# A change to a kernel

A Trainium2 kernel in raw Bass. Each change is traced through the code before it is run; then its result is given, and at the end why.

## The inputs

From the reference program:

~~~python
kernel_name = 'mk_macaron_d1_jaxref_r8_36e828'
_drawn_inputs = setup_inputs
def setup_inputs(seed: int=0):
    np.random.seed(seed)
    _w = jnp.asarray
    def _L0_attn_setup():
        import jax, jax.numpy as jnp
        import numpy as np
        B, N, F, H = (4, 256, 128, 16)
        DH = F // H
        SQRT_D = float(DH) ** 0.5
        key = jax.random.key(seed)
        k1, k2, k3 = jax.random.split(key, 3)
        x = jax.random.normal(k1, (B, N, F), dtype=jnp.float32)
        W_qkv = jax.random.normal(k2, (F, F), dtype=jnp.float32) * (1.0 / np.sqrt(F))
        W_o = jax.random.normal(k3, (F, F), dtype=jnp.float32) * (1.0 / np.sqrt(F))
        return {'x': x, 'W_qkv': W_qkv, 'W_o': W_o}
    _L0_attn_in = _L0_attn_setup()
    def _L0_ffn_setup():
        import jax, jax.numpy as jnp
        import numpy as np
        D, H, E, K = (128, 512, 8, 2)
        B, T = (2, 256)
        def _layernorm(x, g, b, eps=1e-05):
            mu = jnp.mean(x, axis=-1, keepdims=True)
            var = jnp.mean(jnp.square(x - mu), axis=-1, keepdims=True)
            return (x - mu) * jax.lax.rsqrt(var + eps) * g + b
        def _expert(x, g, b, W1, b1, W2, b2, Wo, bo):
            x = _layernorm(x, g, b)
            x1 = x @ W1 + b1
            x2 = jnp.clip(x @ W2 + b2, -20.0, 20.0)
            hidden = jnp.clip(x1 * (x2 * jax.nn.sigmoid(x2)), -10000.0, 10000.0)
            return jnp.clip(hidden @ Wo + bo, -10000.0, 10000.0)
        key = jax.random.key(seed)
        ks = jax.random.split(key, 6)
        s = 0.02
        return {'x': jax.random.normal(ks[0], (B, T, D), jnp.float32), 'ln_g': jnp.ones((D,), jnp.float32), 'ln_b': jnp.zeros((D,), jnp.float32), 'router_w': jax.random.normal(ks[1], (D, E), jnp.float32) * s, 'eg': jnp.ones((E, D), jnp.float32), 'eb': jnp.zeros((E, D), jnp.float32), 'W1': jax.random.normal(ks[2], (E, D, H), jnp.float32) * s, 'b1': jnp.zeros((E, H), jnp.float32), 'W2': jax.random.normal(ks[3], (E, D, H), jnp.float32) * s, 'b2': jnp.zeros((E, H), jnp.float32), 'Wo': jax.random.normal(ks[4], (E, H, D), jnp.float32) * s, 'bo': jnp.zeros((E, D), jnp.float32)}
    _L0_ffn_in = _L0_ffn_setup()
    _d = {'L0_attn_x': _L0_attn_in['x'], 'L0_attn_W_qkv': _L0_attn_in['W_qkv'], 'L0_attn_W_o': _L0_attn_in['W_o'], 'L0_ffn_ln_g': _L0_ffn_in['ln_g'], 'L0_ffn_ln_b': _L0_ffn_in['ln_b'], 'L0_ffn_router_w': _L0_ffn_in['router_w'], 'L0_ffn_eg': _L0_ffn_in['eg'], 'L0_ffn_eb': _L0_ffn_in['eb'], 'L0_ffn_W1': _L0_ffn_in['W1'], 'L0_ffn_b1': _L0_ffn_in['b1'], 'L0_ffn_W2': _L0_ffn_in['W2'], 'L0_ffn_b2': _L0_ffn_in['b2'], 'L0_ffn_Wo': _L0_ffn_in['Wo'], 'L0_ffn_bo': _L0_ffn_in['bo']}
    _x0 = _d['L0_attn_x']
    _d['L0_attn_x'] = jax.random.normal(jax.random.fold_in(jax.random.key(seed), 1), (4, 1024, 128), dtype=_x0.dtype)
    del _x0
    return _d
def setup_inputs(seed=0):
    import zlib
    import numpy as np
    out = dict(_drawn_inputs(seed))
    spreads = {'L0_ffn_ln_g': (1.0, 0.6),
     'L0_ffn_ln_b': (0.0, 0.441),
     'L0_ffn_eg': (1.0, 0.6),
     'L0_ffn_eb': (0.0, 0.8),
     'L0_ffn_b1': (0.0, 0.8),
     'L0_ffn_b2': (0.0, 0.8),
     'L0_ffn_bo': (0.0, 0.1)}
    factors = {'L0_ffn_W1': 6.827, 'L0_ffn_W2': 6.864, 'L0_ffn_Wo': 6.298}
    for name, (base, spread) in spreads.items():
        noise = np.random.default_rng([zlib.crc32(name.encode()), seed]).standard_normal(out[name].shape)
        drawn = base * np.exp(spread * noise) if base else spread * noise
        out[name] = jnp.asarray(drawn.astype(out[name].dtype))
    for name, factor in factors.items():
        out[name] = (out[name] * factor).astype(out[name].dtype)
    return out
~~~

## The kernel

This version passes the check below. Parts that the changes do not touch are left out, as marked.

~~~python
import concourse.bass as bass
from concourse import mybir
from contextlib import ExitStack
F32 = mybir.dt.float32
BF16 = mybir.dt.bfloat16
I32 = mybir.dt.int32
ALU = mybir.AluOpType
ACT = mybir.ActivationFunctionType
AX = mybir.AxisListType
class Tally:
    def __init__(self, sem):
        self.sem, self.value = sem, 0
# ... lines 13 to 15 left out
class Banks:
    def __init__(self, banks, filled, emptied):
        self.banks, self.filled, self.by_act = banks, filled, emptied
        self.place = {}
    def plan(self, name):
        assert name not in self.place, name
        self.place[name] = len(self.place)
    def bank(self, name):
        return self.banks[self.place[name] % len(self.banks)]
    def full(self, name):
        return self.filled, self.place[name] + 1
    def emptied(self, name):
        return self.by_act, self.place[name] + 1
    def empty_before(self, name):
# ... lines 30 to 35 stand in the diff
    E, D, H = w1.shape
    HEADS = 16
    DH = F // HEADS
    SCALE = 1.0 / float(DH) ** 0.5
    EPS = 1e-5
    TOPK = 2
    HC = H // P
    BT = N // P
# ... lines 44 to 50 left out
    GATE, GOES, ROW = F, F + 1, F + 2
# ... lines 52 to 54 left out
    BLOCKS = (TOPK * TOKENS - E) // BLOCK + E
    SLOTS = 6
# ... lines 57 to 70 stand in the diff
    HT = HALF // P
    OPERANDS = 3
    VS = P // TEAM
    VW = VS // 2
    PROBS = 2 * TEAM
    UNITS = 2 * BT
    UNIT = TEAM
    TURN = UNITS * UNIT
    NSCORES = NTEAM * TURN
    V, G, S, TE, Q = nc.vector, nc.gpsimd, nc.scalar, nc.tensor, nc.sync
    stack = ExitStack()
    with stack:
        def sbuf(name, shape, dt=F32, owner=stack):
            return owner.enter_context(nc.sbuf_tensor(name, shape, dt))
        def semaphore(name):
            return stack.enter_context(nc.semaphore(name))
# ... lines 87 to 91 left out
        identity = sbuf("identity", [P, P])
        before = sbuf("before", [P, P], BF16)
        ones = sbuf("ones", [P, P], BF16)
        earlier = sbuf("earlier", [P, E, E])
# ... lines 96 to 111 left out
        wqkv_t = sbuf("wqkv_t", [P, P])
        wo_t = sbuf("wo_t", [P, P])
        class RouteSet:
            def __init__(self, k, owner):
                def buf(name, shape, dt=F32):
                    return sbuf(f"{name}{k}", shape, dt, owner)
                self.stats = buf("stats", [P, BT, 6])
                self.mean_var = buf("mean_var", [P, BT, 2])
                self.shifted = buf("shifted", [P, BT])
                self.rstd = buf("rstd", [P, BT])
                self.xf = buf("xf", [P, BT, F])
                self.xf_t = buf("xf_t", [P, N])
                self.rows = buf("rows", [P, BT, TOPK, ROW])
                self.logits = buf("logits", [P, BT, E])
                self.ties = buf("ties", [P, BT, E, E])
                self.wins = buf("wins", [P, BT, E, E])
                self.rank = buf("rank", [P, BT, E])
                self.is_top = buf("is_top", [P, TOPK, BT, E])
                self.picked = buf("picked", [P, TOPK, BT, E])
                self.top = buf("top", [P, TOPK, BT])
                self.ratio = buf("ratio", [P, BT])
                self.chosen = buf("chosen", [P, BT, E], BF16)
                self.tallies = buf("tallies", [P, 2, BT, E])
                self.counts = buf("counts", [P, BT + 1, E])
                self.place = buf("place", [P, BT, E])
                self.place_f = buf("place_f", [P, TOPK, BT])
                self.place_i = buf("place_i", [P, TOPK, BT], I32)
                self.by_dve = semaphore(f"route_dve{k}")
                self.by_pool = semaphore(f"route_pool{k}")
# ... lines 141 to 148 stand in the diff
        vec_rows = sbuf("vec_rows", [VEC, P], owner=first)
        vecs = sbuf("vecs", [P, VEC], owner=first)
# ... lines 151 to 169 left out
        CHUNKS, CT = 2 * B, T // (2 * B)
# ... lines 171 to 178 left out
        left = sbuf("att_left", [P, OPERANDS, TEAM, N], BF16, minding)
        right = sbuf("att_right", [P, OPERANDS, TEAM, N], BF16, minding)
        values = sbuf("att_values", [P, 2, BT, HEADS, VW], owner=minding)
        neg_part = sbuf("att_neg_part", [P, 2, 2, TEAM, HT], owner=minding)
# ... lines 183 to 185 left out
        probs = sbuf("att_probs", [P, PROBS, HALF], owner=minding)
        o_t = sbuf("att_o_t", [P, 2, HALF], owner=minding)
# ... lines 188 to 193 left out
        y_dram = [nc.dram_tensor(f"y{k}_dram", [RESULTS + BLOCK, F], F32) for k in range(2)]
        q_dram = nc.dram_tensor("q_parts_dram", [B, HEADS, PARTS, DH, N], BF16)
        ones_dram = nc.dram_tensor("ones_dram", [PARTS, PAIR, N], BF16)
# ... lines 197 to 206 left out
        pool_own = Tally(semaphore("pool_own"))
# ... lines 208 to 226 left out
        last_added = semaphore("last_added")
        mixed_in = semaphore("mixed_in")
# ... lines 229 to 236 stand in the diff
        value_bank_blanked = semaphore("value_bank_blanked")
        prep_dve = semaphore("prepare_dve")
# ... lines 239 to 241 left out
        lefts_in = [semaphore(f"lefts_in{s}") for s in range(OPERANDS)]
        rights_in = [semaphore(f"rights_in{s}") for s in range(OPERANDS)]
        ones_in = [semaphore(f"ones_in{s}") for s in range(OPERANDS)]
        max_out = semaphore("max_parts_out")
        max_in = [semaphore(f"max_in{s}") for s in range(OPERANDS)]
        maxed = semaphore("row_max_scores")
        reduced = semaphore("row_max_reduced")
        max_whole = semaphore("max_of_both_halves")
        max_split = semaphore("max_split")
        valued = semaphore("value_products")
        value_copied = semaphore("value_copied")
        finished = semaphore("team_half_finished")
        x_by_pool = semaphore("attended_x_by_pool")
        x_by_dve = semaphore("attended_x_by_dve")
# ... lines 256 to 262 stand in the diff
            rows = y_dram[k][b * TOPK * N:(b + 1) * TOPK * N, :]
            return rows.rearrange("(p t k) f -> p t k f", p=P, k=TOPK)
# ... lines 265 to 288 left out
        def by_act(job, step):
            return set_of(job).by_act, job[4] * ACT_STEPS + step
        def scattered(job):
            tiles = [j[3] for j in JOBS if set_of(j) is set_of(job) and j[4] < job[4]]
# ... lines 293 to 298 stand in the diff
                yield 4, (job, "turn", 4)
            yield 5, (job, "logits")
            yield 9, (job, "tally")
        for job in JOBS[:B]:
            for _, name in route_fillings(job):
                route_bank[job[1]].plan(name)
        WHOLE = (0, 1)
# ... lines 306 to 310 left out
        HALF_UNITS = PAIR * HT * 2
        MAX_UNITS = 2 * NTEAM * HALF_UNITS
        PLACE_LAG = 10
        MAX_FIRST = HALF_UNITS + PLACE_LAG
        max_upto, done = [], MAX_FIRST
        for slot in range(NSCORES):
            done += slot % 2
            max_upto.append(min(done, MAX_UNITS))
        def max_units(slot):
            return range(max_upto[slot - 1] if slot else MAX_FIRST, max_upto[slot])
        def max_of(n):
            h, n = divmod(n, HALF_UNITS)
# ... lines 323 to 328 stand in the diff
            chores[slot].append((what, which, step, part))
        def plan_parts(slots, what, which, step):
            for k, slot in enumerate(slots):
                plan(slot, what, which, step, (k, len(slots)))
        first_chores = [("place", 0, k, WHOLE) for k in range(3)]
        for n in range(1, PLACINGS):
            slot = next(s for s in range(NSCORES) if max_upto[s] >= min((n + 1) * HALF_UNITS + 2, MAX_UNITS))
            for k in range(3):
                plan(slot, "place", n, k)
        for i in range(NTEAM):
# ... lines 339 to 348 stand in the diff
                plan_parts(range(at + 2, at + 10, 2), "mix", b + 1, 0)
                plan_parts(range(at + 15, at + 31, 4), "prepare", b + 1, 0)
                plan(at + 30, "prepare", b + 1, 1)
                plan_parts(range(at + 34, at + 50, 2), "prepare", b + 1, 2)
                for step, wait in ((3, 52), (5, 55), (7, 58), (9, 61)):
                    plan(at + wait, "prepare", b + 1, step)
                plan_parts(range(at + 66, at + 86, 2), "prepare", b + 1, 11)
                for step, wait in ((12, 86), (13, 88), (15, 91)):
                    plan(at + wait, "prepare", b + 1, step)
            if team == 0 and b:
# ... lines 359 to 368 left out
                plan(at + 188, "route", job, 9)
                plan(at + 192, "route", job, 10)
# ... lines 371 to 377 stand in the diff
        def fillings(what, which):
            if what == "place":
# ... lines 380 to 390 left out
        PREPARED = [("prepare", 0, k, (h, 2)) for k, h in ((0, 0), (1, 0), (0, 1), (1, 1), (2, 0), (2, 1))]
# ... lines 392 to 398 left out
        def plan_banks(what, which, step, part):
# ... lines 400 to 411 stand in the diff
            for step in range(ROUTE_STEPS + APART * (B - 1)):
# ... lines 413 to 546 left out
        def sync_write_parts(b, h):
            Q.wait_ge(split_done, b + 1)
            heads = (slice(0, TEAM), slice(TEAM, HEADS))[h]
            for j in range(PARTS):
                Q.dma_start(q_dram[b, heads, j, :, :],
                            parts[heads.start * DH:heads.stop * DH, j, :]).then_inc(q_out[h], 16)
        def sync_ones(s):
# ... lines 554 to 569 stand in the diff
            Q.wait_ge(q_out[min(team, 1)], 16 * PARTS * (b + 1))
            if i >= OPERANDS:
# ... lines 572 to 594 stand in the diff
            i, g = divmod(n, 2)
            s = i % OPERANDS
# ... lines 597 to 599 left out
            Q.wait_ge(max_out, 16 * (n + 1))
# ... lines 601 to 608 stand in the diff
            G.wait_ge(pool_own.sem, pool_own.up())
        def pool_program():
            G.memset(identity[:, :], 0.0).then_inc(pool_made, 1)
# ... lines 612 to 645 left out
            for slot in range(len(chores)):
                for chore in chores[slot]:
                    pool_chore(*chore)
            pool_experts(1)
        def pool_blank(s):
# ... lines 651 to 658 stand in the diff
            for k in range(1, PARTS):
                pool_settle(G.tensor_tensor(rest, rest, mine[:, k - 1, :], ALU.subtract))
                last = G.tensor_copy(mine[:, k, :], rest)
                if k < PARTS - 1:
                    pool_settle(last)
            last.then_inc(max_split, 1)
# ... lines 665 to 686 left out
        def pool_route(job, step, part=WHOLE):
# ... lines 688 to 781 left out
        def scalar_fold(n):
# ... lines 783 to 786 left out
            elif n <= E:
# ... lines 788 to 790 left out
                S.activation(both, both, ACT.Copy, scale=eg_col[:, e:e + 1]).then_inc(fold_act, 1)
        def scalar_route(job, step, part=WHOLE):
            k_ffn, b, t0, nt, _ = job
            r, side = set_of(job), side_of(job)
            if part[0]:
                return
            if step == 3 or (step == 4 and nt > 4):
# ... lines 798 to 811 stand in the diff
                S.activation(r.ratio[:, 0:nt], r.ratio[:, 0:nt], ACT.Exp).then_inc(r.by_act, 1)
        def scalar_turn(k, i):
# ... lines 814 to 817 left out
            S.copy(block_t[:, n % 2, :], turn_bank[n % 2]).then_inc(turn_copied, 1)
# ... lines 819 to 856 left out
        def scalar_weigh(k, i):
# ... lines 858 to 861 left out
            for r in range(BH):
                last = S.activation(y[:, n % YSETS, r, :], back_bank[n % 2][:, r * P:(r + 1) * P], ACT.Copy,
                                    scale=block_rows[:, s, r, GATE:GATE + 1])
            last.then_inc(weighed, 1)
        def scalar_attention():
            S.wait_ge(combined, HC * BLOCKS)
# ... lines 868 to 891 stand in the diff
                    scalar_chore(*chore)
        def scalar_chore(what, which, step, part):
# ... lines 894 to 897 left out
            elif what == "finish" and step == 0:
                i, half = which
# ... lines 900 to 923 stand in the diff
                if b < 2:
                    S.wait_ge(values_blanked, b + 1)
# ... lines 926 to 932 stand in the diff
            if n:
# ... lines 934 to 940 stand in the diff
            instruction.then_inc(dve_own.sem, 1)
# ... lines 942 to 977 left out
        def vector_route(job, step, part=WHOLE):
# ... lines 979 to 1187 left out
        def vector_last_sums():
            for n in range(CHUNKS):
                b, h = divmod(n, 2)
                rows = batch(b)[:, h * CT:(h + 1) * CT, :]
                V.wait_ge(last_in[n], 16)
                for k in range(TOPK):
                    V.tensor_tensor(rows, rows, last_y[:, n, :, k, :], ALU.add).then_inc(last_added, 1)
                    V.wait_ge(last_added, 2 * n + k + 1)
        def vector_attention():
            V.wait_ge(product, BLOCKS)
# ... lines 1198 to 1214 stand in the diff
                    vector_chore(*chore)
        def vector_row_max(n):
# ... lines 1217 to 1225 stand in the diff
                    V.wait_ge(*att_bank.full(("place", h - 2)))
                V.tensor_tensor(neg_max[:, h % 2, :], neg_part[:, h % 2, 0, :, :].rearrange("p j t -> p (j t)"),
                                neg_part[:, h % 2, 1, :, :].rearrange("p j t -> p (j t)"),
                                ALU.min).then_inc(max_whole, 1)
        def vector_chore(what, which, step, part):
            if what == "route":
                vector_route(which, step, part)
            elif what == "finish" and step == 2:
# ... lines 1234 to 1236 left out
                V.wait_ge(*att_bank.emptied(("finish", which)))
# ... lines 1238 to 1300 left out
        def tensor_fold(n):
# ... lines 1302 to 1305 left out
            elif n <= E:
# ... lines 1307 to 1315 left out
                last.then_inc(fold_pe, 1)
        def tensor_route(job, step, part=WHOLE):
            k_ffn, b, t0, nt, _ = job
            r, side = set_of(job), side_of(job)
# ... lines 1320 to 1330 stand in the diff
                    TE.wait_ge(*by_dve(job, XF))
                if k_ffn == 0 and step == 3:
                    TE.wait_ge(pool_made, 2)
                for t in range(4):
                    last = TE.transpose(turn[:, t * P:(t + 1) * P], r.xf[:, at + t, :], identity[:, :])
                last.then_inc(side.filled, 1)
            elif step == 5:
# ... lines 1338 to 1351 stand in the diff
                          start=True, stop=True).then_inc(side.filled, 1)
        def tensor_turn(k, i):
# ... lines 1354 to 1360 left out
            last.then_inc(turned, 1)
        def tensor_experts(k):
            if k == 0:
                TE.wait_ge(fold_dve, 2)
                for job in JOBS[:B]:
# ... lines 1366 to 1372 stand in the diff
                TE.wait_ge(turn_copied, k * BLOCKS + i + 1)
# ... lines 1374 to 1396 left out
        def tensor_second(k, i):
# ... lines 1398 to 1404 left out
            last.then_inc(product, 1)
        def tensor_turn_back(k, i):
# ... lines 1407 to 1410 left out
            for r in range(BH):
                last = TE.transpose(back_bank[n % 2][:, r * P:(r + 1) * P], y_t[:, n % 2, r * P:(r + 1) * P],
                                    identity[:, :])
            last.then_inc(turned_back, 1)
        def tensor_attention():
            TE.wait_ge(w_att_in, 32)
# ... lines 1417 to 1424 stand in the diff
                tensor_row_max(n)
# ... lines 1426 to 1438 stand in the diff
                for chore in chores[slot]:
                    tensor_chore(*chore)
        def tensor_row_max(n):
            i, g, p, t, keys = max_of(n)
            s = i % OPERANDS
# ... lines 1444 to 1473 stand in the diff
            b, team = divmod(i, TEAMS)
            TE.wait_ge(*att_bank.emptied(("prepare", b, 15)))
            if kt == 0:
                if 2 * i + half:
                    TE.wait_ge(value_copied, 2 * i + half)
# ... lines 1479 to 1486 stand in the diff
            if what == "route":
                tensor_route(which, step, part)
# ... lines 1489 to 1497 stand in the diff
                             identity[:, :]).then_inc(att_bank.filled, 1)
            elif what == "finish" and step == 1:
                i, half = which
                TE.wait_ge(value_copied, 2 * i + half + 1)
                for t in range(HT):
                    last = TE.transpose(side[:, t * P:(t + 1) * P], o_t[:, half, t * P:(t + 1) * P], identity[:, :])
                last.then_inc(att_bank.filled, 1)
            elif what == "rows" and step == 0:
                b, half = which
                TE.wait_ge(finished, 2 * (b * TEAMS + TEAMS - 1) + half + 1)
# ... lines 1508 to 1510 left out
            elif what == "rows" and step == 1:
# ... lines 1512 to 1516 left out
                last.then_inc(att_bank.filled, 1)
            elif what == "prepare" and step in (3, 5):
# ... lines 1519 to 1523 left out
                for t in range(HT):
                    last = TE.transpose(side[:, t * P:(t + 1) * P], xh[:, h * HT + t, :], identity[:, :])
                last.then_inc(att_bank.filled, 1)
# ... lines 1527 to 1533 stand in the diff
                h = (step - 13) // 2
                TE.wait_ge(*att_bank.emptied(("prepare", which, 9)))
                for t in range(HT):
                    at = (h * HT + t) * P
                    last = TE.transpose(side[:, t * P:(t + 1) * P], q_t[:, at:at + P], identity[:, :])
                last.then_inc(att_bank.filled, 1)
# ... lines 1540 to 1573 left out
~~~

## The check

Each version is built for the chip and then run in the instruction-level simulator with its race detector on. The run must end, and the outputs must be finite and agree with the reference within bounds. A version can fail by a data race, a semaphore race, a deadlock, NaN or inf, wrong values, a read of memory that it has not written, or a refusal by the build. The simulator fills memory that was never written with NaN and refuses most reads of bytes that still belong to an earlier tile.

## Change 1, to the kernel above

~~~diff
--- before.py
+++ after.py
@@ -30,6 +30,30 @@
         return self.by_act, self.place[name] + 1 - len(self.banks)
     def first(self, name):
         return self.place[name] < len(self.banks)
+class Ring:
+    def __init__(self, banks, filled, by_act, maxed, reduced):
+        self.banks = banks
+        self.filled, self.by_act, self.maxed, self.reduced = filled, by_act, maxed, reduced
+        self.at, self.number, self.holders = {}, {}, []
+        self.count = {1: 0, 2: 0}
+    def plan(self, name, size=1):
+        assert name not in self.at, name
+        self.at[name] = len(self.holders)
+        self.holders += [name] * size
+        self.count[size] += 1
+        self.number[name] = (size, self.count[size])
+    def bank(self, name, k=0):
+        return (self.at[name] + k) % self.banks
+    def full(self, name):
+        size, n = self.number[name]
+        return (self.filled if size == 1 else self.maxed), n
+    def emptied(self, name):
+        size, n = self.number[name]
+        return (self.by_act if size == 1 else self.reduced), n
+    def empty_before(self, name):
+        first = self.at[name] - self.banks
+        earlier = {self.holders[k] for k in range(first, first + self.number[name][0]) if k >= 0}
+        return [self.emptied(other) for other in sorted(earlier, key=lambda other: self.at[other])]
 def build_macaron(nc, x, w_qkv, w_o, ln_g, ln_b, router_w, eg, eb, w1, b1, w2, b2, wo, bo, out):
     P = 128
     B, N, F = x.shape
@@ -57,14 +81,14 @@
     YSETS = 3
     RESULTS = TOPK * TOKENS
     PARTS = 3
-    ROWS = DH * PARTS * PARTS
-    MAIN = ROWS - DH
-    KLOW = ROWS + PARTS
-    HIGH = P - MAIN
-    LEAST_AT = HIGH - DH
-    MAX_AT = (ROWS, LEAST_AT - PARTS)
+    MAIN = DH * PARTS * PARTS - DH
+    TOP, BOTTOM = slice(0, MAIN), slice(MAIN, P)
+    LEAST_AT = (MAIN - DH, MAIN)
+    MAX_AT = (MAIN - DH - PARTS, MAIN + DH)
     TEAM = 4
     PAIR = 2
+    LOWS, HIGHS = slice(0, PAIR), slice(PAIR, TEAM)
+    HEAD_OF = (0, PAIR, 1, PAIR + 1)
     TEAMS = HEADS // TEAM
     NTEAM = B * TEAMS
     HALF = N // 2
@@ -141,8 +165,10 @@
                 self.by_act = semaphore(f"route_act{k}")
                 self.rows_out = [semaphore(f"rows_out{k}_{j}") for j in range(TOPK)]
         sets = [RouteSet(0, stack)]
-        bank = [stack.enter_context(nc.psum_tensor(f"bank{i}", [P, 512], F32)) for i in range(4)]
-        wide = [stack.enter_context(nc.psum_tensor(f"wide{i}", [P, 1024], F32)) for i in range(2)]
+        psum = stack.enter_context(nc.psum_tensor("psum", [P, 8, 512], F32))
+        bank = [psum[:, i, :] for i in range(8)]
+        wide = [psum[:, i:i + 2, :].rearrange("p k n -> p (k n)") for i in (4, 6)]
+        value_bank = bank[7]
         first = ExitStack()
         sets.extend(RouteSet(k, first) for k in range(1, B))
         VEC = 2 * E + 2 * E * HC + E
@@ -229,8 +255,6 @@
         mixed_first = [semaphore(f"mixed_first{h}") for h in range(2)]
         mixed_added = semaphore("mixed_added")
         w_att_in = semaphore("attention_weights_in")
-        w_att_turned = semaphore("attention_weights_turned")
-        w_att_copied = semaphore("attention_weights_copied")
         ones_out = semaphore("ones_out")
         blanked = semaphore("operands_blanked")
         values_blanked = semaphore("values_blanked")
@@ -256,7 +280,7 @@
         out_written = semaphore("out_written")
         route_bank = [Banks([bank[b]], semaphore(f"route_full{b}"), semaphore(f"route_emptied{b}"))
                       for b in range(B)]
-        att_bank = Banks(bank[0:3], semaphore("bank_full"), semaphore("bank_emptied"))
+        att_bank = Ring(7, semaphore("bank_full"), semaphore("bank_emptied"), maxed, reduced)
         def batch_rows(tensor, b):
             return tensor[b * N:(b + 1) * N, :].rearrange("(p t) f -> p t f", p=P)
         def results(k, b):
@@ -293,6 +317,10 @@
             return 16 * sum(tiles)
         def side_of(job):
             return route_bank[job[1]] if job[0] == 0 else att_bank
+        def ring_bank(name):
+            return bank[att_bank.bank(name)]
+        def bank_of(job, name):
+            return route_bank[job[1]].bank(name) if job[0] == 0 else ring_bank(name)
         def route_fillings(job):
             yield 3, (job, "turn", 0)
             if job[3] > 4:
@@ -323,6 +351,8 @@
             p, n = divmod(n, 2 * HT)
             t, keys = divmod(n, 2)
             return h // 2, h % 2, p, t, keys
+        def max_banks(n):
+            return sorted(att_bank.bank(("max", n), k) for k in range(PAIR))
         PLACINGS = 2 * NTEAM
         chores = [[] for _ in range(NSCORES + 2 * TURN)]
         def plan(slot, what, which, step, part=WHOLE):
@@ -339,10 +369,10 @@
             b, team = divmod(i, TEAMS)
             for half in range(2):
                 at = i * TURN + (half + 1) * BT * UNIT
-                for k, wait in enumerate((1, 4, 7)):
+                for k, wait in enumerate((3, 6, 9)):
                     plan(at + wait, "finish", (i, half), k)
                 if team == TEAMS - 1:
-                    for k, wait in enumerate((12, 14, 16)):
+                    for k, wait in enumerate((14, 16, 18)):
                         plan(at + wait, "rows", (b, half), k)
             at = i * TURN
             if team == 0 and b + 1 < B:
@@ -371,7 +401,7 @@
                 plan_parts(range(at + 195, at + 207, 4), "route", job, 11)
                 plan_parts(range(at + 207, at + 239, 2), "route", job, 12)
         for h in range(2):
-            at = NTEAM * TURN + 18 if h else (NTEAM - 1) * TURN + BT * UNIT + 1 + 16
+            at = NTEAM * TURN + 20 if h else (NTEAM - 1) * TURN + BT * UNIT + 19
             for k in range(ROUTE_STEPS):
                 if k != 4:
                     plan(at + (0, 2, 4, 5, 5, 6, 7, 8, 9, 10, 11, 12, 14)[k], "route", JOBS[2 * B - 1 + h], k)
@@ -400,12 +430,21 @@
             for at, name in fillings(what, which):
                 if at == step and part[0] == 0:
                     att_bank.plan(name)
-        for chore in [*PREPARED, *first_chores]:
+        att_bank.plan("weights")
+        for chore in PREPARED:
             plan_banks(*chore)
-        for slot in range(len(chores)):
+        for n in range(MAX_FIRST):
+            att_bank.plan(("max", n), 2)
+            if n == HALF_UNITS + 1:
+                for chore in first_chores:
+                    plan_banks(*chore)
+        for slot in range(0, len(chores), 2):
             if slot < NSCORES:
                 att_bank.plan(("score", slot))
-            for chore in chores[slot]:
+                att_bank.plan(("score", slot + 1))
+                for n in max_units(slot + 1):
+                    att_bank.plan(("max", n), 2)
+            for chore in chores[slot] + chores[slot + 1]:
                 plan_banks(*chore)
         def skewed():
             APART = 2
@@ -554,16 +593,17 @@
             Q.wait_ge(blanked, s + 1)
             Q.wait_ge(ones_out, 16)
             for side in range(2):
-                at = MAX_AT[side]
-                Q.dma_start(left[at:at + PARTS, s, side * PAIR:(side + 1) * PAIR, :],
-                            ones_dram[:, :, :]).then_inc(ones_in[s], 16)
-        LEFT_LOADS, RIGHT_LOADS = 3 + 4, TEAM * PARTS
-        BLOCK_ROWS = DH * PARTS
+                at, columns = MAX_AT[side], (HIGHS, LOWS)[side]
+                Q.dma_start(left[at:at + PARTS, s, columns, :], ones_dram[:, :, :]).then_inc(ones_in[s], 16)
+        LEFT_LOADS = 2 * (PARTS + 1)
+        RIGHT_LOADS = 2 * (PAIR * PARTS + 1)
         def sync_operands(i):
             sync_operand_lefts(i)
-            for h in range(TEAM):
-                for k in range(PARTS):
-                    Q.dma_start(*right_load(i, h, k)).then_inc(rights_in[i % OPERANDS], 16)
+            for n in range(RIGHT_LOADS):
+                Q.dma_start(*right_load(i, n)).then_inc(rights_in[i % OPERANDS], 16)
+        def team_heads(i, side):
+            b, team = divmod(i, TEAMS)
+            return q_dram[b, team * TEAM + side * PAIR:team * TEAM + (side + 1) * PAIR]
         def sync_operand_lefts(i):
             b, team = divmod(i, TEAMS)
             s = i % OPERANDS
@@ -572,23 +612,28 @@
                 Q.wait_ge(*att_bank.full(("score", (i - OPERANDS + 1) * TURN - 1)))
             else:
                 Q.wait_ge(blanked, s + 1)
-            low = q_dram[b, team * TEAM:team * TEAM + PAIR]
-            high = q_dram[b, team * TEAM + PAIR:(team + 1) * TEAM]
-            for k in range(PARTS):
-                Q.dma_start(left[k * BLOCK_ROWS:(k + 1) * BLOCK_ROWS, s, 0:PAIR, :],
-                            low.rearrange("h j d n -> (j d) h n")).then_inc(lefts_in[s], 16)
-            Q.dma_start(left[LEAST_AT:HIGH, s, PAIR:TEAM, :],
-                        high[:, PARTS - 1].rearrange("h d n -> d h n")).then_inc(lefts_in[s], 16)
-            Q.dma_start(left[HIGH:HIGH + 2 * DH, s, PAIR:TEAM, :],
-                        high[:, 0:2].rearrange("h j d n -> (j d) h n")).then_inc(lefts_in[s], 16)
-            for at in (HIGH + 2 * DH, HIGH + 2 * DH + BLOCK_ROWS):
-                Q.dma_start(left[at:at + BLOCK_ROWS, s, PAIR:TEAM, :],
-                            high.rearrange("h j d n -> (j d) h n")).then_inc(lefts_in[s], 16)
-        def right_load(i, h, k):
-            b, team = divmod(i, TEAMS)
-            at = k * BLOCK_ROWS if h < PAIR else LEAST_AT + (2, 0, 1).index(k) * BLOCK_ROWS
-            return (right[at:at + BLOCK_ROWS, i % OPERANDS, h, :],
-                    q_dram[b, team * TEAM + h, k].unsqueeze(0).to_broadcast([PARTS, DH, N]))
+            for side in range(2):
+                heads, columns = team_heads(i, side), (LOWS, HIGHS)[side]
+                for k in range(PARTS):
+                    kept = PARTS - 1 if k == PARTS - 1 else PARTS
+                    at = side * MAIN + k * PARTS * DH
+                    Q.dma_start(left[at:at + kept * DH, s, columns, :],
+                                heads[:, 0:kept].rearrange("h j d n -> (j d) h n")).then_inc(lefts_in[s], 16)
+                at, others = LEAST_AT[side], (HIGHS, LOWS)[side]
+                Q.dma_start(left[at:at + DH, s, others, :],
+                            heads[:, PARTS - 1].rearrange("h d n -> d h n")).then_inc(lefts_in[s], 16)
+        def right_load(i, n):
+            side, n = divmod(n, PAIR * PARTS + 1)
+            heads, s = team_heads(i, side), i % OPERANDS
+            columns, others = ((LOWS, HIGHS), (HIGHS, LOWS))[side]
+            if n == PAIR * PARTS:
+                at = LEAST_AT[side]
+                return right[at:at + DH, s, others, :], heads[:, PARTS - 1].rearrange("h d n -> d h n")
+            h, k = divmod(n, PARTS)
+            kept = PARTS - 1 if k == PARTS - 1 else PARTS
+            at = side * MAIN + k * PARTS * DH
+            return (right[at:at + kept * DH, s, columns.start + h, :],
+                    heads[h, k].unsqueeze(0).to_broadcast([kept, DH, N]))
         def placed_before(n):
             return sum(m // 2 % OPERANDS == n // 2 % OPERANDS for m in range(n))
         def sync_place(n):
@@ -601,8 +646,8 @@
             if i < OPERANDS:
                 Q.wait_ge(blanked, i + 1)
             for side in range(2):
-                heads = slice(side * PAIR, (side + 1) * PAIR)
-                Q.dma_start(right[MAX_AT[side]:MAX_AT[side] + PARTS, s, heads, g * HALF:(g + 1) * HALF],
+                at, heads, columns = MAX_AT[side], (LOWS, HIGHS)[side], (HIGHS, LOWS)[side]
+                Q.dma_start(right[at:at + PARTS, s, columns, g * HALF:(g + 1) * HALF],
                             max_dram[i, g, :, heads, :]).then_inc(max_in[s], 16)
         def pool_settle(instruction):
             instruction.then_inc(pool_own.sem, 1)
@@ -651,8 +696,10 @@
             if s < 2:
                 pool_settle(G.memset(values[:, s, :, :, :], 0.0))
                 G.memset(values[:, s, :, :, DH:DH + 1], 1.0).then_inc(values_blanked, 1)
-            G.memset(left[0:HIGH, s, PAIR:TEAM, :], 0.0)
-            G.memset(right[0:HIGH, s, PAIR:TEAM, :], 0.0).then_inc(blanked, 1)
+            for rows, columns in ((TOP, HIGHS), (BOTTOM, LOWS)):
+                G.memset(left[rows, s, columns, :], 0.0)
+                last = G.memset(right[rows, s, columns, :], 0.0)
+            last.then_inc(blanked, 1)
         def pool_place(n):
             mine, rest = max_parts[:, n % 2, :, :], max_rest[:, :]
             G.wait_ge(*att_bank.emptied(("place", n)))
@@ -798,14 +845,14 @@
                 at = 4 * (step - 3)
                 name = (job, "turn", at)
                 S.wait_ge(*side.full(name))
-                S.copy(r.xf_t[:, at * P:(at + 4) * P], side.bank(name)[:, :]).then_inc(side.by_act, 1)
+                S.copy(r.xf_t[:, at * P:(at + 4) * P], bank_of(job, name)[:, :]).then_inc(side.by_act, 1)
             elif step == 5:
                 S.wait_ge(*side.full((job, "logits")))
-                S.copy(r.logits[:, 0:nt, :], side.bank((job, "logits"))[:, 0:nt * E]
+                S.copy(r.logits[:, 0:nt, :], bank_of(job, (job, "logits"))[:, 0:nt * E]
                        .rearrange("p (t e) -> p t e", e=E)).then_inc(side.by_act, 1)
             elif step == 9:
                 S.wait_ge(*side.full((job, "tally")))
-                S.copy(r.tallies[:, :, 0:nt, :], side.bank((job, "tally"))[:, 0:2 * nt * E]
+                S.copy(r.tallies[:, :, 0:nt, :], bank_of(job, (job, "tally"))[:, 0:2 * nt * E]
                        .rearrange("p (k t e) -> p k t e", k=2, e=E)).then_inc(side.by_act, 1)
             elif step == 10:
                 S.wait_ge(*by_dve(job, LED))
@@ -868,24 +915,24 @@
             S.wait_ge(product, BLOCKS)
             for r in range(YSETS):
                 S.wait_ge(scattered_y[r], y_scatters(BLOCKS, r))
-            S.wait_ge(w_att_turned, 1)
-            S.copy(wqkv_t[:, :], wide[0][:, 0:P])
-            S.copy(wo_t[:, :], wide[0][:, P:2 * P]).then_inc(w_att_copied, 1)
+            S.wait_ge(*att_bank.full("weights"))
+            S.copy(wqkv_t[:, :], ring_bank("weights")[:, 0:P])
+            S.copy(wo_t[:, :], ring_bank("weights")[:, P:2 * P]).then_inc(att_bank.by_act, 1)
             for chore in PREPARED:
                 scalar_chore(*chore)
             S.wait_ge(q_out[0], 16 * PARTS)
-            for h in range(TEAM):
-                for k in range(PARTS):
-                    S.dma_start(*right_load(0, h, k)).then_inc(rights_in[0], 16)
+            for n in range(RIGHT_LOADS):
+                S.dma_start(*right_load(0, n)).then_inc(rights_in[0], 16)
             for chore in first_chores:
                 scalar_chore(*chore)
-            for slot in range(NSCORES):
-                S.wait_ge(*att_bank.full(("score", slot)))
-                if slot >= PROBS and slot % UNIT == 0:
-                    S.wait_ge(valued, slot // UNIT - PROBS // UNIT + 1)
-                S.activation(probs[:, slot % PROBS, :], att_bank.bank(("score", slot))[:, :], ACT.Exp,
-                             scale=SCALE).then_inc(att_bank.by_act, 1)
-                for chore in chores[slot]:
+            for first in range(0, NSCORES, 2):
+                for slot in (first, first + 1):
+                    S.wait_ge(*att_bank.full(("score", slot)))
+                    if slot >= PROBS and slot % UNIT == 0:
+                        S.wait_ge(valued, slot // UNIT - PROBS // UNIT + 1)
+                    S.activation(probs[:, slot % PROBS, :], ring_bank(("score", slot))[:, :], ACT.Exp,
+                                 scale=SCALE).then_inc(att_bank.by_act, 1)
+                for chore in chores[first] + chores[first + 1]:
                     scalar_chore(*chore)
             for slot in range(NSCORES, len(chores)):
                 for chore in chores[slot]:
@@ -900,24 +947,24 @@
                 S.wait_ge(valued, i * UNITS + (half + 1) * BT)
                 if i:
                     S.wait_ge(finished, 2 * (i - 1) + half + 1)
-                S.copy(o_t[:, half, :], bank[3][:, :]).then_inc(value_copied, 1)
+                S.copy(o_t[:, half, :], value_bank[:, :]).then_inc(value_copied, 1)
             elif what == "finish" and step == 1:
                 S.wait_ge(*att_bank.full(("finish", which)))
-                S.copy(o_t[:, which[1], :], att_bank.bank(("finish", which))[:, :]).then_inc(att_bank.by_act, 1)
+                S.copy(o_t[:, which[1], :], ring_bank(("finish", which))[:, :]).then_inc(att_bank.by_act, 1)
             elif what == "rows" and step < 2:
                 b, half = which
                 S.wait_ge(*att_bank.full(("rows", which, step)))
                 if b and step == 0:
                     S.wait_ge(x_by_pool, 2 * (b - 1) + half + 1)
                 S.copy(attn_t[:, half * HALF:(half + 1) * HALF],
-                       att_bank.bank(("rows", which, step))[:, :]).then_inc(att_bank.by_act, 1)
+                       ring_bank(("rows", which, step))[:, :]).then_inc(att_bank.by_act, 1)
             elif what == "prepare" and step in (3, 5, 7, 9):
                 h = (step // 2 - 1) % 2
                 S.wait_ge(*att_bank.full(("prepare", which, step)))
                 if which > 1:
                     S.wait_ge(x_by_pool, 2 * (which - 1))
                 S.copy((xh_t if step < 7 else q_t)[:, h * HALF:(h + 1) * HALF],
-                       att_bank.bank(("prepare", which, step))[:, :]).then_inc(att_bank.by_act, 1)
+                       ring_bank(("prepare", which, step))[:, :]).then_inc(att_bank.by_act, 1)
             elif what == "prepare" and step in (13, 15):
                 b, h = which, (step - 13) // 2
                 S.wait_ge(*att_bank.full(("prepare", b, step)))
@@ -926,7 +973,7 @@
                 else:
                     S.wait_ge(valued, (b - 1) * TEAMS * UNITS)
                 kept = values[:, b % 2, h * HT:(h + 1) * HT, :, 0:DH].rearrange("p t h d -> p (t h) d")
-                S.copy(kept, att_bank.bank(("prepare", b, step))[:, :].rearrange("p (th d) -> p th d", d=DH)
+                S.copy(kept, ring_bank(("prepare", b, step))[:, :].rearrange("p (th d) -> p th d", d=DH)
                        ).then_inc(att_bank.by_act, 1)
         def scalar_place(n):
             S.wait_ge(*att_bank.full(("place", n)))
@@ -934,7 +981,7 @@
                 S.wait_ge(max_split, n)
             if n >= 2:
                 S.wait_ge(max_out, 16 * (n - 1))
-            maxima = att_bank.bank(("place", n))[0:TEAM * HT, 0:P]
+            maxima = ring_bank(("place", n))[0:TEAM * HT, 0:P]
             S.copy(max_rest[:, :], maxima)
             S.copy(max_parts[:, n % 2, 0, :], maxima).then_inc(att_bank.by_act, 1)
         def settle(instruction):
@@ -1198,17 +1245,17 @@
             V.wait_ge(weighed, BLOCKS)
             for r in range(YSETS):
                 V.wait_ge(scattered_y[r], y_scatters(BLOCKS, r))
-            V.memset(bank[3][:, :], 0.0).then_inc(value_bank_blanked, 1)
+            V.memset(value_bank[:, :], 0.0).then_inc(value_bank_blanked, 1)
             for chore in PREPARED:
                 vector_chore(*chore)
             for n in range(MAX_FIRST):
                 vector_row_max(n)
             for chore in first_chores:
                 vector_chore(*chore)
-            for slot in range(NSCORES):
-                for n in max_units(slot):
+            for slot in range(0, NSCORES, 2):
+                for n in max_units(slot + 1):
                     vector_row_max(n)
-                for chore in chores[slot]:
+                for chore in chores[slot] + chores[slot + 1]:
                     vector_chore(*chore)
             for slot in range(NSCORES, len(chores)):
                 for chore in chores[slot]:
@@ -1217,9 +1264,9 @@
             i, g, p, t, keys = max_of(n)
             h = 2 * i + g
             V.wait_ge(maxed, n + 1)
-            V.tensor_reduce(out=neg_part[:, h % 2, keys, p::PAIR, t],
-                            in_=wide[n % 2][:, :].rearrange("p (k n) -> p k n", k=PAIR), axis=AX.X, op=ALU.max,
-                            negate=True).then_inc(reduced, 1)
+            low, high = max_banks(n)
+            V.tensor_reduce(out=neg_part[:, h % 2, keys, p::PAIR, t], in_=psum[:, low:high + 1:high - low, :],
+                            axis=AX.X, op=ALU.max, negate=True).then_inc(reduced, 1)
             if n % HALF_UNITS == HALF_UNITS - 1:
                 V.wait_ge(reduced, n + 1)
                 if h >= 2:
@@ -1320,11 +1367,14 @@
             if part[0]:
                 return
             for at, name in route_fillings(job):
-                if at == step and not side.first(name):
+                if at == step and k_ffn:
+                    for emptied in att_bank.empty_before(name):
+                        TE.wait_ge(*emptied)
+                elif at == step and not side.first(name):
                     TE.wait_ge(*side.empty_before(name))
             if step == 3 or (step == 4 and nt > 4):
                 at = 4 * (step - 3)
-                turn = side.bank((job, "turn", at))
+                turn = bank_of(job, (job, "turn", at))
                 if on_pool(job):
                     TE.wait_ge(xf_by_pool, pool_jobs(job))
                 else:
@@ -1338,14 +1388,14 @@
                 if k_ffn == 0:
                     TE.wait_ge(norm_in, 48)
                 TE.wait_ge(*side.emptied((job, "turn", 4 * (nt > 4))))
-                logits = side.bank((job, "logits"))
+                logits = bank_of(job, (job, "logits"))
                 for t in range(nt):
                     last = TE.matmul(logits[:, t * E:(t + 1) * E], r.xf_t[:, t * P:(t + 1) * P], router_sb[:, :],
                                      start=True, stop=True)
                 last.then_inc(side.filled, 1)
             elif step == 9:
                 TE.wait_ge(*by_dve(job, CHOSEN))
-                tally = side.bank((job, "tally"))
+                tally = bank_of(job, (job, "tally"))
                 flat = r.chosen[:, 0:nt, :].rearrange("p t e -> p (t e)")
                 TE.matmul(tally[:, 0:nt * E], before[:, :], flat, start=True, stop=True)
                 TE.matmul(tally[:, nt * E:2 * nt * E], ones[:, :], flat,
@@ -1366,7 +1416,7 @@
                     TE.wait_ge(*route_bank[job[1]].emptied((job, "tally")))
             else:
                 TE.wait_ge(reduced, MAX_UNITS)
-                TE.wait_ge(att_bank.by_act, len(att_bank.place))
+                TE.wait_ge(att_bank.by_act, att_bank.count[1])
                 TE.wait_ge(value_copied, 2 * NTEAM)
             tensor_turn(k, 0)
             for i in range(BLOCKS):
@@ -1417,8 +1467,9 @@
             TE.wait_ge(weighed, BLOCKS)
             TE.wait_ge(combined, HC * BLOCKS)
             TE.wait_ge(turn_copied, BLOCKS)
-            TE.transpose(wide[0][:, 0:P], o_t[:, 0, 0:P], identity[:, :])
-            TE.transpose(wide[0][:, P:2 * P], o_t[:, 0, P:2 * P], identity[:, :]).then_inc(w_att_turned, 1)
+            TE.transpose(ring_bank("weights")[:, 0:P], o_t[:, 0, 0:P], identity[:, :])
+            TE.transpose(ring_bank("weights")[:, P:2 * P], o_t[:, 0, P:2 * P],
+                         identity[:, :]).then_inc(att_bank.filled, 1)
             for chore in PREPARED:
                 tensor_chore(*chore)
             for n in range(MAX_FIRST):
@@ -1426,13 +1477,13 @@
                 if n == HALF_UNITS + 1:
                     for chore in first_chores:
                         tensor_chore(*chore)
-            for slot in range(NSCORES):
+            for slot in range(0, NSCORES, 2):
                 tensor_scores(slot)
-                for n in max_units(slot):
+                for n in max_units(slot + 1):
                     tensor_row_max(n)
-                if slot % UNIT == 1 and slot > UNIT:
+                if slot % UNIT and slot > UNIT:
                     tensor_values(slot // UNIT - 1)
-                for chore in chores[slot]:
+                for chore in chores[slot] + chores[slot + 1]:
                     tensor_chore(*chore)
             tensor_values(NSCORES // UNIT - 1)
             for slot in range(NSCORES, len(chores)):
@@ -1444,30 +1495,36 @@
             if n % (2 * HALF_UNITS) == 0:
                 TE.wait_ge(lefts_in[s], 16 * LEFT_LOADS * (i // OPERANDS + 1))
                 TE.wait_ge(rights_in[s], 16 * RIGHT_LOADS * (i // OPERANDS + 1))
-            if n >= 2:
-                TE.wait_ge(reduced, n - 1)
-            else:
-                TE.wait_ge(w_att_copied, 1)
-            at = (g * HT + t) * P
-            for k, (rows, j) in enumerate(((slice(0, MAIN), p), (slice(HIGH, P), PAIR + p))):
-                score = TE.matmul(wide[n % 2][:, k * HALF:(k + 1) * HALF], left[rows, s, j, at:at + P],
-                                  right[rows, s, j, keys * HALF:(keys + 1) * HALF], start=True, stop=True)
-            score.then_inc(maxed, 1)
+            for emptied in att_bank.empty_before(("max", n)):
+                TE.wait_ge(*emptied)
+            low, high = max_banks(n)
+            q = slice((g * HT + t) * P, (g * HT + t + 1) * P)
+            k = slice(keys * HALF, (keys + 1) * HALF)
+            TE.matmul(bank[low], left[TOP, s, p, q], right[TOP, s, p, k], start=True, stop=True)
+            TE.matmul(bank[high], left[BOTTOM, s, PAIR + p, q], right[BOTTOM, s, PAIR + p, k],
+                      start=True, stop=True).then_inc(maxed, 1)
         def tensor_scores(slot):
             i, at = divmod(slot, TURN)
             u, j = divmod(at, UNIT)
             half, kt = divmod(u, BT)
-            s = i % OPERANDS
+            s, p = i % OPERANDS, j // 2
             if kt == 0 and j == 0:
                 TE.wait_ge(max_in[s], 16 * 2 * (placed_before(2 * i + half) + 1))
                 if half == 0 and i < OPERANDS:
                     TE.wait_ge(ones_in[s], 32)
-            if not att_bank.first(("score", slot)):
-                TE.wait_ge(*att_bank.empty_before(("score", slot)))
-            rows = slice(0, KLOW if j < PAIR else P)
-            TE.matmul(att_bank.bank(("score", slot))[:, :], left[rows, s, j, kt * P:(kt + 1) * P],
-                      right[rows, s, j, half * HALF:(half + 1) * HALF],
-                      start=True, stop=True).then_inc(att_bank.filled, 1)
+            low, high = ring_bank(("score", slot)), ring_bank(("score", slot + 1))
+            k = slice(kt * P, (kt + 1) * P)
+            q = slice(half * HALF, (half + 1) * HALF)
+            for emptied in att_bank.empty_before(("score", slot)):
+                TE.wait_ge(*emptied)
+            TE.matmul(low, left[TOP, s, p, k], right[TOP, s, p, q], start=True, stop=False)
+            for emptied in att_bank.empty_before(("score", slot + 1)):
+                TE.wait_ge(*emptied)
+            TE.matmul(high, left[BOTTOM, s, PAIR + p, k], right[BOTTOM, s, PAIR + p, q], start=True, stop=False)
+            TE.matmul(low, left[TOP, s, PAIR + p, k], right[TOP, s, PAIR + p, q],
+                      start=False, stop=True).then_inc(att_bank.filled, 1)
+            TE.matmul(high, left[BOTTOM, s, p, k], right[BOTTOM, s, p, q],
+                      start=False, stop=True).then_inc(att_bank.filled, 1)
         def tensor_values(n):
             i, u = divmod(n, UNITS)
             half, kt = divmod(u, BT)
@@ -1479,8 +1536,8 @@
                 else:
                     TE.wait_ge(value_bank_blanked, 1)
             TE.wait_ge(*att_bank.emptied(("score", UNIT * (n + 1) - 1)))
-            for j in range(TEAM):
-                last = TE.matmul(bank[3][j * VS:j * VS + VW, :], values[:, b % 2, kt, team * TEAM + j, :],
+            for j, head in enumerate(HEAD_OF):
+                last = TE.matmul(value_bank[head * VS:head * VS + VW, :], values[:, b % 2, kt, team * TEAM + head, :],
                                  probs[:, (UNIT * n + j) % PROBS, :], start=(kt == 0), stop=(kt == BT - 1))
             last.then_inc(valued, 1)
         def tensor_chore(what, which, step, part):
@@ -1489,9 +1546,9 @@
                 return
             for at, name in fillings(what, which):
                 if at == step:
-                    side = att_bank.bank(name)
-                    if not att_bank.first(name):
-                        TE.wait_ge(*att_bank.empty_before(name))
+                    side = ring_bank(name)
+                    for emptied in att_bank.empty_before(name):
+                        TE.wait_ge(*emptied)
             if what == "place" and step == 0:
                 TE.wait_ge(max_whole, which + 1)
                 TE.transpose(side[0:TEAM * HT, 0:P], neg_max[:, which % 2, :],
@@ -1527,7 +1584,7 @@
             elif what == "prepare" and step in (7, 9):
                 h = (step - 7) // 2
                 TE.wait_ge(*att_bank.emptied(("prepare", which, 3 + 2 * h)))
-                TE.wait_ge(w_att_copied, 1)
+                TE.wait_ge(*att_bank.emptied("weights"))
                 TE.matmul(side[:, :], wqkv_t[:, :], xh_t[:, h * HALF:(h + 1) * HALF],
                           start=True, stop=True).then_inc(att_bank.filled, 1)
             elif what == "prepare" and step in (13, 15):
~~~

### Trace

1. The diff, hunk by hunk.
- New class `Ring`: seven PSUM banks handed out in plan order, size 1 counted on `filled`/`by_act`, size 2 on `maxed`/`reduced`.
- Row constants: `MAIN`, `TOP`, `BOTTOM`, `LEAST_AT`, `MAX_AT`, `LOWS`, `HIGHS`, `HEAD_OF`.
- One `psum` tensor [128, 8, 512]; `bank`, `wide`, `value_bank = bank[7]` become views.
- `w_att_turned`, `w_att_copied` removed; "weights" joins the ring.
- `att_bank = Ring(7, ...)`; helpers `ring_bank`, `bank_of`, `max_banks`.
- "finish", "rows" and the last "route" chores move two slots later.
- Bank planning in slot pairs, with the max units.
- `sync_ones`, `sync_operand_lefts`, `right_load`, `sync_place`, `pool_blank`: new layout of `left` and `right`, new load counts.
- Scalar, vector and tensor loops run in pairs of slots; bank names are swapped.
- `tensor_row_max` writes two ring banks, `tensor_scores` issues four matmuls, `tensor_values` permutes heads.

2. Constants. DH = 8, PARTS = 3, so MAIN = 72 − 8 = 64. TOP = 0:64, BOTTOM = 64:128. LEAST_AT = (56, 64). MAX_AT = (53, 72). N = 1024, BT = 8, HALF = 512, HT = 4, UNITS = 16, TURN = 64, NTEAM = 16, NSCORES = 1024, HALF_UNITS = 16, MAX_FIRST = 26, MAX_UNITS = 512. Matmul and memset operands start at partition 0 or 64. PSUM is 8 × 2 KiB, as before.

3. Main blocks of `left`. Side 0, columns LOWS: k = 0 rows 0:24, k = 1 rows 24:48, k = 2 rows 48:64 (kept = 2). Side 1, columns HIGHS: rows 64:88, 88:112, 112:128. `right_load` writes the same rows with part k broadcast over kept. The 64 rows hold the eight part products other than (2, 2). All rows of TOP × LOWS and BOTTOM × HIGHS are written.

4. Extra blocks. Side 0 puts part 2 of the low heads in rows 56:64, columns HIGHS; side 1 puts part 2 of the high heads in rows 64:72, columns LOWS. `sync_ones` writes rows 53:56 × HIGHS and 72:75 × LOWS of `left`. `sync_place` writes low heads' maxima at 53:56 × HIGHS and high heads' at 72:75 × LOWS of `right`. Are the other rows written? `pool_blank` zeroes (TOP, HIGHS) and (BOTTOM, LOWS) of both tensors. `left[TOP, s, PAIR + p]` therefore carries ones, part 2 and zeros of low head p, matching the third matmul; `left[BOTTOM, s, p]` matches the fourth.

5. Is `blanked` a signal for all four memsets? It rides on the last, rows 64:128, while two others write rows 0:64. The Trainium skill, GPSIMD Engine Reference, says each Q7 core takes its share of the instructions in turn and an instruction completes when all eight cores have signalled, idle ones included. The last completion thus follows each core's earlier shares. The first `right_load(0, n)` on ScalarE now writes blanked rows 56:72 after only `S.wait_ge(q_out[0], 16 * PARTS)`. The old code's load at LEAST_AT = 56 also fell in blanked rows 0:64, and the chain from `blanked` to `q_out[0]` lies in lines left out, so this stays open.

6. Load counts. Lefts: 2 × (3 + 1) = 8 = LEFT_LOADS. Rights: 2 × (6 + 1) = 14 = RIGHT_LOADS. TensorE waits for 128 and 224 on the first use, full counts. `ones_in` 32 and `max_in` 32 per placing still match two DMAs each.

7. Plan order against issue order. `done += slot % 2` grows only on odd slots, so `max_units` is empty on even slots and `max_units(slot + 1)` loses none. TensorE issues weights, PREPARED, max 0..17, `first_chores`, max 18..25, then per pair score, score + 1, max, chores: the planned order. ScalarE empties size-1 names in the same order. `len(chores)` = 1152 is even.

8. Ring waits. A max unit at position a waits on holders a − 7 and a − 6. When a % 7 = 6 the banks are 6 and 0; sorted low = 0, high = 6, and `psum[:, 0:7:6, :]` reads banks 0 and 6. TensorE puts head p in low and head PAIR + p in high, matching `p::PAIR`. `emptied` of max n is `reduced` ≥ n + 1, the count VectorE raises. "place" 0 is emptied by ScalarE after `max_whole` ≥ 1, which VectorE gives after unit 15, so units from 18 on are not stuck behind it.

9. Values. Old condition slot % 4 == 1; new, even slot with slot % 4 = 2 and slot > 4: slot 6 gives unit 0, slot 1022 unit 254, the tail unit 255. ScalarE at slot 8 waits `valued` ≥ 1, issued in pair 6. Probs j = 0..3 hold heads 0, 2, 1, 3 = HEAD_OF. "finish" step 0 at at + 3 sits in pair at + 2, where unit at/4 − 1 is issued, and it waits `valued` ≥ at/4. The next kt = 0 unit comes in pair at + 6 and waits `value_copied`. No cycle forms.

10. `tensor_scores`, accumulation. `low` and `high` are different banks, each with its own `start=True`, so the written-bits of one group are not cleared by the other. `low` is written twice from TOP and `high` twice from BOTTOM; no bank sees two row tiles within a pair. The third matmul raises `filled` for slot, the fourth for slot + 1.

11. Row tiles across ring turns. Seven is odd, so a bank written from TOP is later written from BOTTOM. The Trainium skill, PSUM — Partial Sum Buffer, warns that different row tiles must not write one bank at once. The new write waits on `empty_before`, which follows the reader, which followed `filled` or `maxed`. That closes it.

12. Neighbouring banks. ScalarE's exp of `low` may run while the fourth matmul writes `high`: different banks. For a wrapped max unit VectorE's pattern steps over banks 1..5 without addressing them, while other engines use them. Whether the detector tracks that strided pattern by bank or by span is not shown.

13. Removed waits. `w_att_copied` for max 0 and 1 protected `wide[0]`; "weights" is now position 0 and the holder at position 7 waits on it through `empty_before`. `reduced` ≥ n − 1 is replaced likewise. The weights transposes into bank 0 wait `weighed`, `combined`, `turn_copied`. The memset of bank 7, formerly bank 3, waits `product`, `weighed` and the scatters; the first experts' use of `wide[1]` is in lines left out. The second experts wait `reduced` ≥ 512, `by_act` ≥ `count[1]` and `value_copied` ≥ 32.

14. The row maximum omits the (2, 2) term, as the old slices did; the value only stabilises exp. The late route chore for h = 1 starts at slot 1044, after "rows" step 2 at 1042. For h = 0: 960 + 32 + 19 = 1011, after 992 + 18 = 1010.

15. Weighing. No printed line shows a certain fault. Layout, counts and ring order close. The riskiest new access is the reuse of a ring bank by another row tile or engine, closed by `for emptied in att_bank.empty_before(...)`. Possible faults remain in the strided wrapped read and in unseen orderings, both races. The forecast is a pass.

Verdict before the run: it passes the check (chance of passing: 66 in 100).

### Result

The version failed with a data race.

~~~text
RaceCondition: Serialization hazard (Pool instruction with Q7 core 4 writing SBUF partitions 64-79 then Pool instruction with Q7 core 0 writing SBUF partitions 64-79): the earlier instruction is Pool instruction #172 and engine Pool is only synchronized with Pool instructions through #171 when the current instruction issues; two Q7 cores both reading, or both writing, the same 16 SBUF partitions at the same time can corrupt data and hang the Pool engine (seen on trn2 hardware). Make the Pool engine wait for the earlier instruction's completion before it issues the current one.
Earlier instruction:
I-3894 :  PL Memset wait:S[pool_own]>=3 out=[dt.float32@att_values_set+8:[[4096, 128], [16, 128]]] mode=Const constant=1065353216  update:S[values_blanked]++1
Current instruction:
I-3897 :  PL Memset out=[dt.bfloat16@att_left_set+786432:[[12288, 64], [1, 2048]]] mode=Const constant=0 
~~~

## Trying a fix

The earlier instruction, I-3894, is the memset of ones into `values`: 128 partitions, so core 4 writes 64-79. I-3897 is `G.memset(left[rows, s, columns, :], 0.0)` for `BOTTOM`: 64 partitions starting at 64. Cores are counted from the operand's start, so core 0 writes 64-79. Pool is synchronized only through #171, and I-3894 is #172. Step 5's core-by-core argument needs one core per partition group; the new `BOTTOM` operand breaks that. The same slip recurs in its `right` memset and with `s = 1`. A repair must keep one mapping or settle on both sides. Blanking all 128 rows and all columns cures every place in `pool_blank`, since the loads overwrite the main blocks after blanking.

~~~diff
--- before.py
+++ after.py
@@ -697,8 +697,6 @@
                 pool_settle(G.memset(values[:, s, :, :, :], 0.0))
                 G.memset(values[:, s, :, :, DH:DH + 1], 1.0).then_inc(values_blanked, 1)
-            for rows, columns in ((TOP, HIGHS), (BOTTOM, LOWS)):
-                G.memset(left[rows, s, columns, :], 0.0)
-                last = G.memset(right[rows, s, columns, :], 0.0)
-            last.then_inc(blanked, 1)
+            G.memset(left[:, s, :, :], 0.0)
+            G.memset(right[:, s, :, :], 0.0).then_inc(blanked, 1)
         def pool_place(n):
             mine, rest = max_parts[:, n % 2, :, :], max_rest[:, :]
~~~

Every memset in `pool_blank` now starts at partition 0, so core 4 alone serves 64-79; `blanked` still rises once per slot. Left loads wait for it directly. The new risk is the wider area: ScalarE's `right_load(0, n)` waits only on `q_out[0]`, and bytes shared with earlier buffers may need waits in left-out lines. The old overlap at row 56 makes the first likely ordered. The wrapped PSUM read may still hide a fault. A pass is somewhat likelier than not. Chance of passing: 66 in 100.

The patched version passed the check.

The run confirms that the check accepts one core mapping, the wider blanking and the unchanged wrapped read; the patched version was not run on a chip. It cures the fault, giving up the `TOP`/`BOTTOM` split of the blanking. Step 5's "follows each core's earlier shares" needs no fixed partitions, so `BOTTOM` does not break it. "must" is too strong: another engine could blank. ScalarE's load order rests on left-out lines.

## Why change 1 failed

The rule comes from the message: two Q7 cores must not both read, or both write, the same 16 SBUF partitions at once, even in different tensors. The passing kernel had the same `values` memset, but `left[0:HIGH, ...]` and `right[0:HIGH, ...]` followed it. Both started at partition 0, so each partition kept its core.

The message reports corruption and hangs on trn2.

The trace in hindsight. Step 5 visited `pool_blank` and asked of its Pool memsets "Is `blanked` a signal for all four memsets?". It did not look at the neighbour before them, the `values` memset that raises `values_blanked` with no Pool wait after it. Step 2 recorded that memset operands start at partition 0 or 64 and drew nothing from it. Its sentence is false for the outputs of the value matmuls, `value_bank[head * VS:head * VS + VW, :]`: `VS` is 32, so they start at partitions 0, 32, 64 and 96. That has no part in this failure. Neither asked whether a partition keeps its Q7 core when the start partition changes.

The diff showed the novelty: the memsets at `0:HIGH` stayed as memsets at `TOP`, and memsets at `BOTTOM` were added. The GPSIMD page cited in step 5 also warns that consecutive Pool instructions are no barrier between cores. Step 15's "No printed line shows a certain fault" was therefore false, and it named the wrong riskiest access.

Step 15 also left two races possible. The patched version keeps the strided wrapped read and the waits before ScalarE's `right_load(0, n)`, and the check accepted both.

To carry over. When a change adds a GpSimd compute instruction or moves the start partition of one, list the Pool compute instructions before and after it in which another Q7 core reads or writes the same 16 partitions, in any tensor. Where both read or both write them, check that Pool waits for the earlier one's completion before it issues the later one.
